# A change to a kernel

A Trainium2 kernel in Tile for eight cores. Each change is traced through the code before it is run; then its result is given, and at the end why.

## The inputs

From the reference program:

~~~python
kernel_name = 'mk_seq_postln_d1_jaxref_r8_a51fd0'
~~~

The reference program's inputs, by name, type and shape, before any split over the cores:

~~~text
L0_attn_x: bfloat16 [4, 1024, 128]
L0_attn_w_aq: bfloat16 [128, 8, 128]
L0_attn_w_ak: bfloat16 [128, 8, 128]
L0_attn_w_av: bfloat16 [128, 8, 128]
L0_attn_w_ao: bfloat16 [8, 128, 128]
L0_ffn_w1_w: bfloat16 [512, 128]
L0_ffn_w1_s: bfloat16 [512]
L0_ffn_w2_w: bfloat16 [512, 128]
L0_ffn_w2_s: bfloat16 [512]
L0_ffn_h1_w: bfloat16 [512, 512]
L0_ffn_h1_s: bfloat16 [512]
L0_ffn_h2_w: bfloat16 [512, 512]
L0_ffn_h2_s: bfloat16 [512]
L0_ffn_w3_w: bfloat16 [128, 512]
L0_ffn_w3_s: bfloat16 [128]
~~~

## The kernel

This version passes the check below.

~~~python
import numpy as np
import ml_dtypes
from contextlib import ExitStack
import concourse.bass as bass
from concourse import mybir
from concourse.libnrt import (
    PhysicalAddress,
    get_dma_mask_from_physical,
    logical_to_physical_core_id,
)
F32 = mybir.dt.float32
BF16 = mybir.dt.bfloat16
ACT = mybir.ActivationFunctionType
ALU = mybir.AluOpType
ENG = mybir.EngineType
NH = 4
T = 1024
EPS = 1e-5
ALL = ("core_a", "core_b", "hbm")
CHUNKS = {"W": (0, 4), "U": (4, 2), "V": (6, 2)}
def input_shard_spec():
    spec = {
        "L0_attn_x": (("core_a", "core_b"), None, None),
        "L0_attn_w_aq": (None, "hbm", None),
        "L0_attn_w_ak": (None, "hbm", None),
        "L0_attn_w_av": (None, "hbm", None),
        "L0_attn_w_ao": ("hbm", None, None),
    }
    for n in ("w1", "w2", "h1", "h2", "w3"):
        spec[f"L0_ffn_{n}_w"] = (ALL, None)
        spec[f"L0_ffn_{n}_s"] = (ALL,)
    return spec
def _tables():
    pos = np.arange(T, dtype=np.float64)
    freq = np.power(10000.0, -np.arange(64, dtype=np.float64) / 64)
    ang = freq[:, None] * pos[None, :]
    cos = np.cos(ang)
    sin = np.sin(ang)
    tab = np.zeros((128, 2, 2, 512), np.float64)
    for half in range(2):
        for row in (0, 64):
            tab[row : row + 64, half, 0] = cos[:, half * 512 : half * 512 + 512]
            tab[row : row + 64, half, 1] = sin[:, half * 512 : half * 512 + 512]
    pair = np.zeros((128, 2, 128))
    for r in range(8):
        for a in range(16):
            pair[r * 16 + a, 0, (r // 2) * 16 + a] = 1
            pair[r * 16 + a, 1, 64 + (r // 2) * 16 + a] = 1
    small = np.concatenate([np.eye(128), pair.reshape(128, 256)], axis=1)
    bf = ml_dtypes.bfloat16
    return np.ascontiguousarray(tab.reshape(128, 2048)).astype(bf), small.astype(bf)
def _score_tiles(q0, nq):
    tiles = []
    cur, width = [], 0
    off = [(J, max(0, J + 1 - q0)) for J in range(q0 + nq - 1)]
    for J, i0 in sorted(off, key=lambda p: p[1]):
        w = (nq - i0) * 128
        for t in tiles:
            if t[1] + w <= 512:
                t[0].append((J, i0, nq - i0, t[1]))
                t[1] += w
                break
        else:
            tiles.append([[(J, i0, nq - i0, 0)], w])
    diag = [(q0 + i, i, 1, i * 128) for i in range(nq)]
    if nq * 128 + tiles[-1][1] <= 512:
        short = tiles.pop()
        tiles.append([diag + [(J, i0, n, c + nq * 128) for J, i0, n, c in short[0]], nq * 128 + short[1]])
    else:
        tiles.append([diag, nq * 128])
    return tiles[-1:] + tiles[:-1]
def kernel(tc, ins, outs):
    nc = tc.nc
    out = outs[0]
    x = ins["L0_attn_x"]
    tab_np, small_np = _tables()
    tab_d = nc.inline_tensor(tab_np, name="rope_tab")
    small_d = nc.inline_tensor(small_np, name="small_tab")
    V, G = nc.vector, nc.gpsimd
    es = ExitStack()
    with es:
        const = es.enter_context(tc.tile_pool(name="const", bufs=1))
        work = es.enter_context(tc.tile_pool(name="work", bufs=2))
        dram = es.enter_context(tc.tile_pool(name="dram", bufs=1, space=bass.MemoryType.DRAM))
        ps_s = es.enter_context(tc.tile_pool(name="ps_s", bufs=2, space=bass.MemoryType.PSUM))
        ps_r = es.enter_context(tc.tile_pool(name="ps_r", bufs=4, space=bass.MemoryType.PSUM))
        rx, snd, fin, gat = {}, {}, {}, {}
        for c, (q0, nq) in CHUNKS.items():
            rx[c] = const.tile([128, nq, 128], BF16, name=f"rx{c}")
            snd[c] = const.tile([128, nq, 128], BF16, name=f"snd{c}")
            fin[c] = const.tile([128, nq // 2, 128], BF16, name=f"fin{c}")
            gat[c] = dram.tile([4, nq * 128, 128], BF16, name=f"gat{c}")
        wmine = const.tile([128, 704], BF16, name="wmine")
        wall = const.tile([128, 8, 704], BF16, name="wall")
        cc = es.enter_context(
            tc.collective(
                replica_groups=[list(range(8))],
                shared_outs=[*(t[:] for t in rx.values()), *(t[:] for t in gat.values()), wall[:]],
                sems=7,
            )
        )
        sem_rx = dict(zip("WUV", cc.sems[0:3]))
        sem_gat = dict(zip("WUV", cc.sems[3:6]))
        sem_w = cc.sems[6]
        small = const.tile([128, 384], BF16, name="small")
        tab = const.tile([128, 2, 2, 512], BF16, name="tab")
        xn = const.tile([128, 8, 128], BF16, name="xn")
        wq = const.tile([128, 512], BF16, name="wq")
        wk = const.tile([128, 512], BF16, name="wk")
        wv = const.tile([128, 512], BF16, name="wv")
        wo = const.tile([128, 4, 128], BF16, name="wo")
        w12 = const.tile([128, 128], BF16, name="w12")
        h12 = const.tile([128, 512], BF16, name="h12")
        w3n = const.tile([16, 512], BF16, name="w3n")
        s12 = const.tile([128, 1], BF16, name="s12")
        sh12 = const.tile([128, 1], BF16, name="sh12")
        s3 = const.tile([16, 1], BF16, name="s3")
        ident = small[:, 0:128]
        xr = x[0].rearrange("(k p) m -> p k m", p=128)
        col = lambda n: ins[f"L0_ffn_{n}_s"][:].rearrange("(p o) -> p o", o=1)
        nc.sync.dma_start(out=xn[:, 0:4], in_=xr[:, 0:4])
        nc.scalar.dma_start(out=small[:, 0:128], in_=small_d[:, 0:128])
        nc.scalar.dma_start(out=wk[:], in_=ins["L0_attn_w_ak"][:].rearrange("m h d -> m (h d)"))
        nc.sync.dma_start(out=wq[:], in_=ins["L0_attn_w_aq"][:].rearrange("m h d -> m (h d)"))
        nc.sync.dma_start(out=tab[:, 0], in_=tab_d[:, 0:1024])
        nc.sync.dma_start(out=wv[:], in_=ins["L0_attn_w_av"][:].rearrange("m h d -> m (h d)"))
        nc.sync.dma_start(out=wo[:], in_=ins["L0_attn_w_ao"][:].rearrange("h d m -> d h m"))
        nc.sync.dma_start(out=xn[:, 4:8], in_=xr[:, 4:8])
        nc.sync.dma_start(out=tab[:, 1], in_=tab_d[:, 1024:2048])
        nc.sync.dma_start(out=h12[0:64], in_=ins["L0_ffn_h1_w"][:])
        nc.sync.dma_start(out=h12[64:128], in_=ins["L0_ffn_h2_w"][:])
        nc.sync.dma_start(out=w12[0:64], in_=ins["L0_ffn_w1_w"][:])
        nc.sync.dma_start(out=w12[64:128], in_=ins["L0_ffn_w2_w"][:])
        nc.sync.dma_start(out=w3n[:], in_=ins["L0_ffn_w3_w"][:])
        nc.sync.dma_start(out=small[:, 128:384], in_=small_d[:, 128:384])
        warm = const.tile([128, 512], BF16, name="warm")
        V.memset(warm[:], 0.0)
        warm_f = const.tile([128, 1], F32, name="warm_f")
        nc.scalar.activation(out=warm_f[:], in_=warm[:, 0:1], func=ACT.Exp)
        mhalf = const.tile([128, 2, 1], F32, name="mhalf")
        G.memset(mhalf[:], -0.5)
        vp = const.tile([128, 8, 4, 130], BF16, name="vp")
        G.memset(vp[:, :, :, 128:130], 1.0)
        with nc.allow_non_contiguous_dma(reason="small scale vectors"):
            G.dma_start(out=s12[0:64], in_=col("w1"))
            G.dma_start(out=s12[64:128], in_=col("w2"))
            G.dma_start(out=sh12[0:64], in_=col("h1"))
            G.dma_start(out=sh12[64:128], in_=col("h2"))
            G.dma_start(out=s3[:], in_=col("w3"))
        def warmup(n):
            pt = ps_s.tile([128, 1024], F32, name="pwarm", tag="s")
            for _ in range(n):
                nc.tensor.matmul(pt[:, 0:512], lhsT=warm[:, 0:128], rhs=warm[:], start=True, stop=True)
        xT = const.tile([128, 1024], BF16, name="xT")
        rot = {
            kind: [const.tile([128, 2, 1024], BF16, name=f"{kind}r{p}") for p in range(2)] for kind in "qk"
        }
        wraw = {"q": wq, "k": wk}
        wvT = const.tile([128, 512], BF16, name="wvT")
        wvo = const.tile([128, 512], BF16, name="wvo")
        def evac(eng, out, in_):
            if eng is V:
                V.tensor_copy(out, in_)
            else:
                nc.scalar.copy(out=out, in_=in_)
        def xpose(hf, eng):
            pt = ps_r.tile([128, 512], BF16, name="pt", tag="r")
            for k in range(4):
                nc.tensor.transpose(pt[:, k * 128 : k * 128 + 128], xn[:, hf * 4 + k, :], ident)
            evac(eng, xT[:, hf * 512 : hf * 512 + 512], pt[:])
        def rope(kind, p, hf, eng=None, eng2=None):
            rhs = xT[:, hf * 512 : hf * 512 + 512]
            ab = work.tile([128, 2, 512], BF16, name="ab", bufs=3)
            t = work.tile([128, 2, 2, 512], BF16, name="ropet", bufs=3)
            def part(eo):
                def go():
                    pr = ps_r.tile([128, 512], F32, name="pr", tag="r")
                    for hh in range(2):
                        c = (2 * p + hh) * 128 + eo * 64
                        nc.tensor.matmul(
                            pr[hh * 64 : hh * 64 + 64, :], lhsT=wraw[kind][:, c : c + 64], rhs=rhs, start=True, stop=True
                        )
                    evac(eng if eo == 0 else eng2, ab[:, eo, :], pr[:])
                    V.tensor_tensor(
                        out=t[:, eo],
                        in0=ab[:, eo, :].rearrange("p (o n) -> p o n", o=1).to_broadcast([128, 2, 512]),
                        in1=tab[:, hf],
                        op=ALU.mult,
                    )
                    if eo == 1:
                        dst = rot[kind][p]
                        c = slice(hf * 512, hf * 512 + 512)
                        V.tensor_tensor(out=dst[:, 0, c], in0=t[:, 0, 0], in1=t[:, 1, 1], op=ALU.subtract)
                        G.tensor_tensor(out=dst[:, 1, c], in0=t[:, 1, 0], in1=t[:, 0, 1], op=ALU.add)
                return go
            return [part(0), part(1)]
        def vprep():
            pt = ps_r.tile([128, 512], BF16, name="pt", tag="r")
            for h in range(4):
                nc.tensor.transpose(pt[:, h * 128 : h * 128 + 128], wv[:, h * 128 : h * 128 + 128], ident)
            nc.scalar.copy(out=wvT[:], in_=pt[:])
        def vprep2():
            pw = ps_r.tile([128, 512], F32, name="pw", tag="r")
            for h in range(4):
                nc.tensor.matmul(
                    pw[:, h * 128 : h * 128 + 128], lhsT=wvT[:, h * 128 : h * 128 + 128], rhs=wo[:, h, :], start=True, stop=True
                )
            nc.scalar.copy(out=wvo[:], in_=pw[:])
        def vproj(k, eng=None):
            def go():
                pv_ = ps_r.tile([128, 512], F32, name="pvp", tag="r")
                nc.tensor.matmul(pv_[:], lhsT=xT[:, k * 128 : k * 128 + 128], rhs=wvo[:], start=True, stop=True)
                evac(eng, vp[:, k, :, 0:128], pv_[:].rearrange("p (h d) -> p h d", h=4))
            return go
        w12s = const.tile([128, 128], BF16, name="w12s")
        h12s = const.tile([128, 512], BF16, name="h12s")
        w3s = const.tile([16, 512], BF16, name="w3s")
        def wscale():
            V.tensor_scalar(out=w12s[:], in0=w12[:], scalar1=s12[:], scalar2=None, op0=ALU.mult)
            for dst, src, sc in ((h12s, h12, sh12), (w3s, w3n, s3)):
                V.tensor_scalar(
                    out=dst[:].rearrange("p (k R j) -> p k R j", k=4, R=8),
                    in0=src[:].rearrange("p (R k j) -> p k R j", k=4, R=8),
                    scalar1=sc[:],
                    scalar2=None,
                    op0=ALU.mult,
                )
        def wpose():
            pt = ps_r.tile([128, 704], BF16, name="ptw", tag="r")
            nc.tensor.transpose(pt[:, 0:128], w12s[:], ident)
            for k in range(4):
                nc.tensor.transpose(pt[:, 128 + k * 128 : 256 + k * 128], h12s[:, k * 128 : k * 128 + 128], ident)
            for k in range(4):
                nc.tensor.transpose(pt[:, 640 + k * 16 : 656 + k * 16], w3s[:, k * 128 : k * 128 + 128], small[0:16, 0:16])
            V.tensor_copy(wmine[:].rearrange("p (j n) -> p n j", j=16), pt[:].rearrange("p (n j) -> p n j", j=16))
            inc = cc.remote_dma_broadcast_einops(wall[:], wmine[:], remote_sem=sem_w, repeat="R p n -> S p R n")
            cc.wait_inc(sem_w, inc, acquire=[wall[:]])
        wallv = wall[:].rearrange("p R (j n) -> p n (R j)", j=16)
        def w_l1(which, c):
            return wallv[:, which * 4 + c, :]
        def w_h(which, k, c):
            return wallv[:, 8 + k * 8 + which * 4 + c, :]
        def w_o(k):
            return wallv[:, 40 + k, :]
        acc = {c: const.tile([128, nq, 128], F32, name=f"acc{c}") for c, (q0, nq) in CHUNKS.items()}
        def attn(c, p):
            q0, nq = CHUNKS[c]
            tiles = _score_tiles(q0, nq)
            P = work.tile([128, 4, 2, 512], BF16, name="P", bufs=2)
            qr, kr = rot["q"][p], rot["k"][p]
            where = {}
            spieces = []
            for n, (items, width) in enumerate(tiles):
                for J, i0, ni, o in items:
                    for i in range(ni):
                        where[J, i0 + i] = (n, o + i * 128)
                def score(n=n, items=items, width=width):
                    ps = ps_s.tile([128, 2, 512], F32, name="ps", tag="s")
                    for J, i0, ni, o in items:
                        for eo in range(2):
                            for hh in range(2):
                                rows = slice(hh * 64, hh * 64 + 64)
                                qc = (q0 + i0) * 128
                                nc.tensor.matmul(
                                    ps[:, hh, o : o + ni * 128],
                                    lhsT=kr[rows, eo, J * 128 : J * 128 + 128],
                                    rhs=qr[rows, eo, qc : qc + ni * 128],
                                    start=(eo == 0),
                                    stop=(eo == 1),
                                )
                    nc.scalar.activation(
                        out=P[:, n, :, 0:width], in_=ps[:, :, 0:width], func=ACT.Exp, scale=1.0 / 128
                    )
                    if n == 0:
                        dg = P[:, n, :, 0 : nq * 128].rearrange("p h (b i) -> p h b i", i=128)
                        G.affine_select(
                            out=dg,
                            in_=dg,
                            pattern=[[0, 2], [0, nq], [1, 128]],
                            compare_op=ALU.is_ge,
                            fill=0.0,
                            base=0,
                            channel_multiplier=-1,
                        )
                spieces.append(score)
            def pvpart(hh, i0):
                def go():
                    pv = ps_r.tile([128, 2, 256], F32, name="pv", tag="r")
                    h = 2 * p + hh
                    for s in range(2):
                        last = q0 + i0 + s
                        for J in range(last + 1):
                            n, o = where[J, i0 + s]
                            nc.tensor.matmul(
                                pv[:, s, 0:129],
                                lhsT=P[:, n, hh, o : o + 128],
                                rhs=vp[:, J, h, 0:129],
                                start=(J == 0),
                                stop=(J == last),
                            )
                    rinv = work.tile([128, 2, 1], F32, name="rinv")
                    V.reciprocal(rinv[:], pv[:, :, 128:129])
                    tmp = work.tile([128, 2, 128], F32, name="tmp", bufs=3)
                    V.tensor_tensor(
                        out=tmp[:], in0=pv[:, :, 0:128], in1=rinv[:].to_broadcast([128, 2, 128]), op=ALU.mult
                    )
                    ac = acc[c][:, i0 : i0 + 2, :]
                    if h == 0:
                        V.scalar_tensor_tensor(
                            out=ac, in0=xn[:, q0 + i0 : q0 + i0 + 2, :], scalar=0.5, in1=tmp[:], op0=ALU.mult, op1=ALU.add
                        )
                    elif h == 3:
                        V.tensor_tensor(out=snd[c][:, i0 : i0 + 2, :], in0=ac, in1=tmp[:], op=ALU.add)
                    else:
                        G.tensor_tensor(out=ac, in0=ac, in1=tmp[:], op=ALU.add)
                return go
            return spieces, [pvpart(hh, i0) for hh in range(2) for i0 in range(0, nq, 2)]
        def a2a(c):
            inc = cc.remote_dma_broadcast_einops(
                rx[c][:], snd[c][:], remote_sem=sem_rx[c], rearrange="R (S a) k m -> S (R a) k m"
            )
            cc.wait_inc(sem_rx[c], inc, acquire=[rx[c][:]])
        def layernorm(src, dst, nt):
            st = work.tile([128, 2, 6], F32, name="st")
            mv = work.tile([128, 2, 2], F32, name="mv")
            for t in range(nt):
                V.bn_stats(out=st[:, t, :], in_=src[:, t, :])
                V.bn_aggr(out=mv[:, t, :], in_=st[:, t, :])
            ve = work.tile([128, 2, 1], F32, name="ve")
            V.tensor_scalar(out=ve[:, 0:nt], in0=mv[:, 0:nt, 1:2], scalar1=EPS, scalar2=None, op0=ALU.add)
            rstd = work.tile([128, 2, 1], F32, name="rstd")
            G.tensor_tensor(out=rstd[:, 0:nt], in0=ve[:, 0:nt], in1=mhalf[:, 0:nt], op=ALU.pow)
            for t in range(nt):
                V.tensor_scalar(
                    out=dst[:, t, :], in0=src[:, t, :], scalar1=mv[:, t, 0:1], scalar2=rstd[:, t, :], op0=ALU.subtract, op1=ALU.mult
                )
        def ffn(c):
            q0, nq = CHUNKS[c]
            nt = nq // 2
            N = nt * 128
            S = {}
            def f_in():
                p1 = ps_r.tile([128, nt, 128], F32, name="p1", tag="r")
                rv = rx[c][:].rearrange("p (t o) m -> p t o m", o=2)
                for o in range(2):
                    nc.tensor.matmul(
                        p1[:], lhsT=small[:, 128 + o * 128 : 256 + o * 128], rhs=rv[:, :, o, :], start=(o == 0), stop=(o == 1)
                    )
                S["y"] = work.tile([128, nt, 128], BF16, name=f"y{c}")
                layernorm(p1, S["y"], nt)
            def f_t():
                pt = ps_r.tile([128, N], BF16, name="pt", tag="r")
                for t in range(nt):
                    nc.tensor.transpose(pt[:, t * 128 : t * 128 + 128], S["y"][:, t, :], ident)
                S["yT"] = work.tile([128, N], BF16, name=f"yT{c}")
                V.tensor_copy(S["yT"][:], pt[:])
                S["h"] = work.tile([128, 4, N], BF16, name=f"h0{c}")
            kk = 4 // nt
            parts = 2 if c == "V" else 1
            step = kk // parts
            def f_l1(k0):
                def go():
                    ab = ps_s.tile([128, 2, kk, N], F32, name="pab", tag="s")
                    for h in range(parts):
                        for which in range(2):
                            for k in range(h * step, h * step + step):
                                nc.tensor.matmul(
                                    ab[:, which, k, :], lhsT=w_l1(which, k0 + k), rhs=S["yT"][:], start=True, stop=True
                                )
                    for h in range(parts):
                        ks = slice(h * step, h * step + step)
                        th = work.tile([128, step, N], F32, name=f"th{step}")
                        nc.scalar.activation(out=th[:], in_=ab[:, 0, ks], func=ACT.Tanh, scale=0.5)
                        V.scalar_tensor_tensor(out=th[:], in0=th[:], scalar=1.0, in1=ab[:, 0, ks], op0=ALU.add, op1=ALU.mult)
                        V.scalar_tensor_tensor(
                            out=S["h"][:, k0 + h * step : k0 + h * step + step, :],
                            in0=th[:],
                            scalar=0.5,
                            in1=ab[:, 1, ks],
                            op0=ALU.mult,
                            op1=ALU.mult,
                        )
                return go
            def f_h(which):
                def go():
                    ph = ps_s.tile([128, 4, N], F32, name="ph", tag="s")
                    hn = work.tile([128, 4, N], BF16, name=f"h{which + 1}{c}")
                    w = 4 // parts
                    def first(o, k):
                        return k == 0 and (parts == 1 or o == 0)
                    def end(o, k):
                        return k == 3 and (parts == 1 or o == 3)
                    for kh in range(parts):
                        for o in range(4):
                            for k in range(kh * w, kh * w + w):
                                nc.tensor.matmul(
                                    ph[:, o, :], lhsT=w_h(which, k, o), rhs=S["h"][:, k, :], start=first(o, k), stop=end(o, k)
                                )
                    for oh in range(parts):
                        os_ = slice(oh * w, oh * w + w)
                        nc.scalar.activation(out=hn[:, os_], in_=ph[:, os_], func=ACT.Gelu)
                    S["h"] = hn
                return go
            def f_out():
                po = ps_r.tile([128, nt, 128], F32, name="po", tag="r")
                for t in range(nt):
                    for k in range(4):
                        nc.tensor.matmul(
                            po[:, t, :], lhsT=S["h"][:, k, t * 128 : t * 128 + 128], rhs=w_o(k), start=(k == 0), stop=(k == 3)
                        )
                z = work.tile([128, nt, 128], F32, name=f"z{c}")
                V.tensor_tensor(out=z[:], in0=po[:], in1=S["y"][:], op=ALU.add)
                layernorm(z, fin[c], nt)
                gather(c)
            return [f_in, f_t, *[f_l1(k0) for k0 in range(0, 4, kk)], f_h(0), f_h(1), f_out]
        def gather(c):
            q0, nq = CHUNKS[c]
            nt = nq // 2
            sem = sem_gat[c]
            for arm in tc.SwitchCoreId([ENG.Pool, ENG.SP]):
                r = arm.logical % 8
                dst_phys = logical_to_physical_core_id(arm.logical - r, arm.node_id_4, trn_type="TRN2")
                pa = PhysicalAddress.from_phys(dst_phys, node_id=arm.node_id_4)
                mask = get_dma_mask_from_physical(arm.pa.phys, dst_phys)
                dv = gat[c][:].rearrange("b (t o c a) m -> c o b a t m", t=nt, o=2, c=8, a=16)[r]
                cc.remote_dma(
                    dv, fin[c][:], remote_sem=sem, pid=pa.pnc, routing_id=pa.rid, dma_engine_mask=mask
                )
                if r == 0:
                    total = 0
                    for rr in range(8):
                        sp = logical_to_physical_core_id(arm.logical + rr, arm.node_id_4, trn_type="TRN2")
                        total += bin(get_dma_mask_from_physical(sp, dst_phys)).count("1")
                    cc.wait_inc(sem, total, acquire=[gat[c][:]])
                    ov = out[:, q0 * 128 : (q0 + nq) * 128, :].rearrange("b (s r) m -> s b (r m)", s=16)
                    iv = gat[c][:].rearrange("b (s r) m -> s b (r m)", s=16)
                    nc.sync.dma_start(out=ov, in_=iv)
        def mix(main, *fillers):
            fill = [f for fs in fillers for f in fs]
            n = len(main)
            done = 0
            for i, m in enumerate(main):
                m()
                want = (len(fill) * (i + 1)) // n
                while done < want:
                    fill[done]()
                    done += 1
        def run(*fs):
            for f in fs:
                f()
        warmup(6)
        xpose(0, None)
        ropes = {(k, p, hf): rope(k, p, hf, None, V if p else None) for hf in range(2) for p in range(2) for k in "kq"}
        (sw0, pw0), (sw1, pw1) = attn("W", 0), attn("W", 1)
        (su0, pu0), (su1, pu1) = attn("U", 0), attn("U", 1)
        (sv0, pv0), (sv1, pv1) = attn("V", 0), attn("V", 1)
        fw, fu, fv = ffn("W"), ffn("U"), ffn("V")
        vps = [vproj(k, (None, V)[k in (5, 7)]) for k in range(8)]
        R = ropes
        run(*R["k", 0, 0], *R["q", 0, 0])
        xpose(1, None)
        vprep()
        run(*R["k", 0, 1])
        vprep2()
        run(R["q", 0, 1][0], sw0[0], R["q", 0, 1][1], vps[0], sw0[1], vps[1], sw0[2], vps[2], vps[3])
        run(R["k", 1, 0][0], su0[0], pw0[0], R["k", 1, 0][1], vps[4], su0[1], pw0[1], R["q", 1, 0][0], su0[2])
        run(R["q", 1, 0][1], vps[5], pw0[2], pw0[3], sw1[0], pu0[0], R["k", 1, 1][0], sw1[1], pu0[1], R["k", 1, 1][1])
        run(sw1[2], sv0[0], vps[6], pw1[0], R["q", 1, 1][0], sv0[1], pw1[1], R["q", 1, 1][1], vps[7], pw1[2], sv0[2], pw1[3])
        a2a("W")
        run(sv0[3], pv0[0], su1[0], wscale, wpose, su1[1], pv0[1], su1[2])
        with tc.manual_schedule(engines={ENG.PE}):
            run(sv1[0], fw[0], pu1[0], sv1[1], pu1[1], sv1[2], fw[1])
            a2a("U")
            run(sv1[3], fw[2], pv1[0], fw[3])
            with tc.high_priority():
                run(pv1[1])
                a2a("V")
            run(fu[0], fw[4], fu[1], fu[2])
            with tc.high_priority():
                fv[0]()
            run(fw[5])
            with tc.high_priority():
                run(*fv[1:3])
            run(fu[3], fw[6])
            with tc.high_priority():
                run(fv[3])
            run(fu[4])
            with tc.high_priority():
                run(fv[4])
            run(fu[5])
            with tc.high_priority():
                run(fv[5])
~~~

## The check

Each version is built for the chip and then run in the instruction-level simulator with its race detector on. The run must end, and the outputs must be finite and agree with the reference within bounds. A version can fail by a data race, a semaphore race, a deadlock, NaN or inf, wrong values, a read of memory that it has not written, or a refusal by the build. The simulator fills memory that was never written with NaN and refuses most reads of bytes that still belong to an earlier tile. Tile gives a tile its slot at its first write; tiles of one tag take their slots in the order in which the code first writes them, while other ready work may be reordered; a deadlock over slots is found when the kernel is built. The race detector takes semaphore waits and drains, with what follows from them, as order. Queue order serves between TensorE's matmuls and transposes, except in the row-tile case below; on another engine it does not order a compute instruction's write after an earlier compute instruction's read, whatever the distance. It also counts as data races, when nothing orders them, two engines on one PSUM bank and 32-partition quadrant, reads included; two matmuls from different row tiles of one tiling mode into one bank and quadrant; and two Pool instructions in which different Q7 cores both read or both write the same 16 partitions, the cores being counted from each operand's start partition. A wait on an engine's compute instruction covers its earlier compute instructions. Most reads of SBUF or PSUM bytes last written under another tensor's name are refused, padding included.

## Change 1, to the kernel above

~~~diff
--- before.py
+++ after.py
@@ -88,20 +88,21 @@
         for c, (q0, nq) in CHUNKS.items():
             rx[c] = const.tile([128, nq, 128], BF16, name=f"rx{c}")
             snd[c] = const.tile([128, nq, 128], BF16, name=f"snd{c}")
-            fin[c] = const.tile([128, nq // 2, 128], BF16, name=f"fin{c}")
-            gat[c] = dram.tile([4, nq * 128, 128], BF16, name=f"gat{c}")
+        for g in range(2):
+            fin[g] = const.tile([128, 2, 128], BF16, name=f"fin{g}")
+            gat[g] = dram.tile([4, 512, 128], BF16, name=f"gat{g}")
         wmine = const.tile([128, 704], BF16, name="wmine")
         wall = const.tile([128, 8, 704], BF16, name="wall")
         cc = es.enter_context(
             tc.collective(
                 replica_groups=[list(range(8))],
                 shared_outs=[*(t[:] for t in rx.values()), *(t[:] for t in gat.values()), wall[:]],
-                sems=7,
+                sems=6,
             )
         )
         sem_rx = dict(zip("WUV", cc.sems[0:3]))
-        sem_gat = dict(zip("WUV", cc.sems[3:6]))
-        sem_w = cc.sems[6]
+        sem_gat = cc.sems[3:5]
+        sem_w = cc.sems[5]
         small = const.tile([128, 384], BF16, name="small")
         tab = const.tile([128, 2, 2, 512], BF16, name="tab")
         xn = const.tile([128, 8, 128], BF16, name="xn")
@@ -119,9 +120,9 @@
         xr = x[0].rearrange("(k p) m -> p k m", p=128)
         col = lambda n: ins[f"L0_ffn_{n}_s"][:].rearrange("(p o) -> p o", o=1)
         nc.sync.dma_start(out=xn[:, 0:4], in_=xr[:, 0:4])
-        nc.scalar.dma_start(out=small[:, 0:128], in_=small_d[:, 0:128])
         nc.scalar.dma_start(out=wk[:], in_=ins["L0_attn_w_ak"][:].rearrange("m h d -> m (h d)"))
-        nc.sync.dma_start(out=wq[:], in_=ins["L0_attn_w_aq"][:].rearrange("m h d -> m (h d)"))
+        nc.sync.dma_start(out=small[:, 0:128], in_=small_d[:, 0:128])
+        nc.scalar.dma_start(out=wq[:], in_=ins["L0_attn_w_aq"][:].rearrange("m h d -> m (h d)"))
         nc.sync.dma_start(out=tab[:, 0], in_=tab_d[:, 0:1024])
         nc.sync.dma_start(out=wv[:], in_=ins["L0_attn_w_av"][:].rearrange("m h d -> m (h d)"))
         nc.sync.dma_start(out=wo[:], in_=ins["L0_attn_w_ao"][:].rearrange("h d m -> d h m"))
@@ -155,7 +156,11 @@
         rot = {
             kind: [const.tile([128, 2, 1024], BF16, name=f"{kind}r{p}") for p in range(2)] for kind in "qk"
         }
-        wraw = {"q": wq, "k": wk}
+        weo = {kind: const.tile([128, 2, 2, 2, 64], BF16, name=f"weo{kind}") for kind in "kq"}
+        for kind, raw in (("k", wk), ("q", wq)):
+            w5 = raw[:].rearrange("m (p hh eo d) -> m p eo hh d", p=2, hh=2, eo=2)
+            for p in range(2):
+                V.tensor_copy(weo[kind][:, p], w5[:, p])
         wvT = const.tile([128, 512], BF16, name="wvT")
         wvo = const.tile([128, 512], BF16, name="wvo")
         def evac(eng, out, in_):
@@ -175,11 +180,9 @@
             def part(eo):
                 def go():
                     pr = ps_r.tile([128, 512], F32, name="pr", tag="r")
-                    for hh in range(2):
-                        c = (2 * p + hh) * 128 + eo * 64
-                        nc.tensor.matmul(
-                            pr[hh * 64 : hh * 64 + 64, :], lhsT=wraw[kind][:, c : c + 64], rhs=rhs, start=True, stop=True
-                        )
+                    nc.tensor.matmul(
+                        pr[:], lhsT=weo[kind][:, p, eo].rearrange("m a d -> m (a d)"), rhs=rhs, start=True, stop=True
+                    )
                     evac(eng if eo == 0 else eng2, ab[:, eo, :], pr[:])
                     V.tensor_tensor(
                         out=t[:, eo],
@@ -410,41 +413,34 @@
                         )
                 z = work.tile([128, nt, 128], F32, name=f"z{c}")
                 V.tensor_tensor(out=z[:], in0=po[:], in1=S["y"][:], op=ALU.add)
-                layernorm(z, fin[c], nt)
-                gather(c)
+                if c == "W":
+                    layernorm(z, fin[0], nt)
+                    gather(0)
+                else:
+                    layernorm(z, fin[1][:, "UV".index(c) : "UV".index(c) + 1, :], 1)
+                    if c == "V":
+                        gather(1)
             return [f_in, f_t, *[f_l1(k0) for k0 in range(0, 4, kk)], f_h(0), f_h(1), f_out]
-        def gather(c):
-            q0, nq = CHUNKS[c]
-            nt = nq // 2
-            sem = sem_gat[c]
+        def gather(g):
+            sem = sem_gat[g]
             for arm in tc.SwitchCoreId([ENG.Pool, ENG.SP]):
                 r = arm.logical % 8
                 dst_phys = logical_to_physical_core_id(arm.logical - r, arm.node_id_4, trn_type="TRN2")
                 pa = PhysicalAddress.from_phys(dst_phys, node_id=arm.node_id_4)
                 mask = get_dma_mask_from_physical(arm.pa.phys, dst_phys)
-                dv = gat[c][:].rearrange("b (t o c a) m -> c o b a t m", t=nt, o=2, c=8, a=16)[r]
+                dv = gat[g][:].rearrange("b (t o c a) m -> c o b a t m", t=2, o=2, c=8, a=16)[r]
                 cc.remote_dma(
-                    dv, fin[c][:], remote_sem=sem, pid=pa.pnc, routing_id=pa.rid, dma_engine_mask=mask
+                    dv, fin[g][:], remote_sem=sem, pid=pa.pnc, routing_id=pa.rid, dma_engine_mask=mask
                 )
                 if r == 0:
                     total = 0
                     for rr in range(8):
                         sp = logical_to_physical_core_id(arm.logical + rr, arm.node_id_4, trn_type="TRN2")
                         total += bin(get_dma_mask_from_physical(sp, dst_phys)).count("1")
-                    cc.wait_inc(sem, total, acquire=[gat[c][:]])
-                    ov = out[:, q0 * 128 : (q0 + nq) * 128, :].rearrange("b (s r) m -> s b (r m)", s=16)
-                    iv = gat[c][:].rearrange("b (s r) m -> s b (r m)", s=16)
+                    cc.wait_inc(sem, total, acquire=[gat[g][:]])
+                    ov = out[:, g * 512 : g * 512 + 512, :].rearrange("b (s r) m -> s b (r m)", s=16)
+                    iv = gat[g][:].rearrange("b (s r) m -> s b (r m)", s=16)
                     nc.sync.dma_start(out=ov, in_=iv)
-        def mix(main, *fillers):
-            fill = [f for fs in fillers for f in fs]
-            n = len(main)
-            done = 0
-            for i, m in enumerate(main):
-                m()
-                want = (len(fill) * (i + 1)) // n
-                while done < want:
-                    fill[done]()
-                    done += 1
         def run(*fs):
             for f in fs:
                 f()
@@ -469,24 +465,21 @@
         a2a("W")
         run(sv0[3], pv0[0], su1[0], wscale, wpose, su1[1], pv0[1], su1[2])
         with tc.manual_schedule(engines={ENG.PE}):
-            run(sv1[0], fw[0], pu1[0], sv1[1], pu1[1], sv1[2], fw[1])
+            run(sv1[0], pu1[0], fw[0], sv1[1], pu1[1])
             a2a("U")
-            run(sv1[3], fw[2], pv1[0], fw[3])
+            run(sv1[2], fw[1], fw[2], sv1[3], fw[3], pv1[0], fu[0])
             with tc.high_priority():
                 run(pv1[1])
                 a2a("V")
-            run(fu[0], fw[4], fu[1], fu[2])
+            run(fw[4], fu[1], fu[2])
             with tc.high_priority():
                 fv[0]()
             run(fw[5])
             with tc.high_priority():
                 run(*fv[1:3])
-            run(fu[3], fw[6])
+            run(fu[3], fw[6], fu[4])
             with tc.high_priority():
                 run(fv[3])
-            run(fu[4])
-            with tc.high_priority():
-                run(fv[4])
             run(fu[5])
             with tc.high_priority():
-                run(fv[5])
+                run(*fv[4:6])
~~~

### Trace

1. Hunks in order.
 - `fin`/`gat`: now keyed by g in {0, 1}, shapes [128,2,128] and [4,512,128].
 - Collective: `sems=6`; `sem_gat = cc.sems[3:5]`, `sem_w = cc.sems[5]`.
 - Loads: `small[:, 0:128]` moves to sync, `wq` to scalar.
 - `weo`: two new const tiles [128,2,2,2,64], filled by four Vector copies from `wk` and `wq`; `wraw` goes.
 - `rope`: one matmul with 128 stationary columns replaces two of 64, into `pr` (tag r).
 - `f_out`: W writes `fin[0]`; U and V each write one slice of `fin[1]`; only V calls `gather(1)`.
 - `gather`: indexed by g, t=2 in the view, output columns g*512 on.
 - `mix` removed; the final PE order is rearranged.

2. Semaphore indices. `sems[0:3]` serves rx, `sems[3:5]` gives two gather semaphores, and `sems[5]` is the weight one: six in all, none shared. `gather(0)` and `gather(1)` each run once, so each semaphore sees one send per core. Rank 0's `total` sums the mask bits of eight senders, and each sender still issues one `cc.remote_dma` per group. The count matches the wait.

3. Weight permutation. Old columns were `c = (2 * p + hh) * 128 + eo * 64`. The view `"m (p hh eo d) -> m p eo hh d"` addresses p*256 + hh*128 + eo*64 + d. At p=0, eo=1, hh=1 that is column 192; the old c is 128+64=192. At p=1, eo=0, hh=1 it is 384, and the old c is 384. The stationary column hh*64+d lands at output partition hh*64+d, which is the former row slice of `pr`. Each element is written once with start=True over 512 fp32 columns, one bank. The product is the same.

4. Legality and writers of `weo`. The copy is [128,2,2,64] bf16, SBUF to SBUF, partition in dim 0. The last two dims of `weo[kind][:, p, eo]` are contiguous, so `"m a d -> m (a d)"` is a valid [128,128] operand. Both p slices are written for each kind before any rope is traced, and those writes depend on the loads of `wk` and `wq`. Growth is 2 KiB per partition. Swapping load queues leaves the tracked dependencies on the tiles in place, and `ident` still comes from `small[:, 0:128]`.

5. Could the wider matmul create a row-tile conflict? `pr` now uses all 128 contraction rows, as before; only its column tiling went. The 64-row matmuls in `score` write `ps[:, hh, ...]`, where one hh spans 512 fp32, so hh=0 and hh=1 sit in different banks. Tag s holds two slots of two banks and tag r four of one: eight banks, no sharing. That closes it.

6. Does the merged gather map tokens correctly? After the pair sum, partition is o*64 + b*16 + a and the block is 2t+o. The view gives token t*256 + o*128 + c*16 + a. For group 0, t=0,1 covers blocks 0..3 of W. For group 1, U (q0=4) is in slice 0: t=0, o=0/1 is output token 512+0 or 512+128, blocks 4 and 5. V (q0=6) is in slice 1: 512+256 and 512+384, blocks 6 and 7. Last element: t=1, o=1, c=7, a=15 gives 256+128+112+15=511, inside 512. The `out` slice for g=1 is 512:1024. The [2,4,16,2,128] against [128,2,128] pairing is the one the W chunk used with nt=2.

7. Is `fin[1]` complete when sent? `"UV".index(c)` gives slice 0:1 for U and 1:2 for V; `layernorm(..., 1)` runs only t=0 and writes `dst[:, 0, :]` of that slice. The U write is traced in `fu[5]`, and `gather(1)` is traced in `fv[5]`, later. High priority can move ready work, but the remote DMA reads the whole tile and so depends on both writes. No half is unwritten or unordered.

8. Coverage of the new order. W has seven pieces (two `f_l1`, since kk=2), U and V six. Listed: fw[0]; fw[1], fw[2], fw[3]; fw[4]; fw[5]; fw[6]. For U: fu[0]; fu[1], fu[2]; fu[3]; fu[4]; fu[5]. For V: fv[0]; fv[1:3]; fv[3]; fv[4:6]. Each runs once, and each `S["h"]` is consumed in order. For scores, sv1[0], [1], [2], [3] all precede pv1[0] and pv1[1]; pu1[0] and pu1[1] precede `a2a("U")`; pv1[1] precedes `a2a("V")`. The h=2 accumulate precedes the h=3 write of `snd`.

9. Slots of tag P, bufs=2. First writes run W0, U0, W1, V0, U1, V1. V1 at sv1[0] needs V0 released, and pv0[0] and pv0[1] are before it; U1 is read by pu1 while V1 is live, two slots. No piece needs a third.

10. Slots of tags s and r under the fixed PE order. Tag s: sv1[0], sv1[1], sv1[2], fw[2], sv1[3], fw[3], fw[4], fu[2], fw[5], fv[2], fu[3], fu[4], fv[3], fv[4]. Each tile is filled by one piece and drained by Scalar or Vector work needing no later PE piece, so two suffice. Tag r near the moved piece: pu1[0], fw[0], pu1[1], fw[1], pv1[0], fu[0], pv1[1]. pv1[1] reuses a slot whose readers (reciprocal and multiply, or layernorm) wait on no later matmul. Tags th2 and th4 are drained within their piece.

11. Could fu[0] before pv1[1] close a cross-core cycle? It waits for every core's U send, which depends on pu1[1], earlier in PE order on every core, and on nothing of V. If `gather(0)` on rank 0 holds Pool and SP, it needs the peers' W results; those need the W and weight exchanges, whose sends precede their waits. All cores share one issue order, so a V wait standing ahead of a gather has its V send ahead too. No cycle appears.

12. Removed lines. `mix` has no caller, `wraw` no remaining reader, and no loop reads the old `gat["W"]` keys; `shared_outs` takes `gat.values()`, now two tiles. The waits dropped are those of the third gather, whose buffer went with it.

13. Weighing. No fault was found. The riskiest new access is the `gather(1)` read of `fin[1]`, written in halves by two chunks; its full-tile source `fin[g][:]`, traced after both layernorms, closes it. The next risk is the changed PE order, closed by the slot walk. A small doubt remains over builder behaviour around slots. The forecast is a pass.

Verdict before the run: it passes the check (chance of passing: 88 in 100).

### Result

The version passed the check.

## Why change 1 passed

A near version read memory that it had not written, or went out of bounds:

~~~text
concourse.bass_interp.WorkerFailure: Worker process crashed during simulation: 2 (exit code 1), 3 (exit code 1), 4 (exit code 1), 5 (exit code 1), 6 (exit code 1), 7 (exit code 1), 8 (exit code 1)
Worker 2 raised RuntimeError: Attempt to read data for sbuf tensor P_217 (id: 69) accessed memory that's potentially conflicting with
- P_216 (line 252, id: 68)
(The other workers' errors are in this exception's `raised`, and on stderr.)
~~~

From that version to this one:

~~~diff
--- before.py
+++ after.py
@@ -468,5 +468,5 @@
             run(sv1[0], pu1[0], fw[0], sv1[1], pu1[1])
             a2a("U")
-            run(sv1[2], fw[1], pv1[0], fw[2], sv1[3], fw[3], fu[0])
+            run(sv1[2], fw[1], fw[2], sv1[3], fw[3], pv1[0], fu[0])
             with tc.high_priority():
                 run(pv1[1])
~~~

The place most easily broken is chunk V's probability tile P for heads 2 and 3.

`_score_tiles(6, 2)` returns four tiles:
- Tile 0 holds the diagonals and J=6 (384 columns).
- Tiles 1, 2 and 3 hold J=0,1, then J=2,3, then J=4,5 (512 columns each).

Only `sv1[3]` writes `P[:, 3]`. `pv1[0]` loops J from 0 to 6 for s=0 and to 7 for s=1, so both rows read tile 3.

The near version ran `pv1[0]` before `sv1[3]`. This one has `fw[2], sv1[3], fw[3], pv1[0]`, so the bytes are written under this tile's name before they are read.

The near message refuses a read of P_217 over bytes of P_216. The message names no instruction. Likely P_217 is V's second P and P_216 its first, left in the slot: first-write order with bufs=2, and releases in the printed order, put V's second tile where the first had been.

The deciding rule comes from the check's text and the message: most reads of bytes that still belong to an earlier tile are refused. That Tile cannot depend on a write traced later follows from its tracking through access history. The simulator pass settles nothing about the chip.

The trace in hindsight. Step 8 decided it: the four score pieces "all precede pv1[0] and pv1[1]", which is the order the near version broke. It did not say that tile 3 carries J=4 and J=5, nor that `pv1[0]` reads them, and step 13 ranked the `fin[1]` halves as the riskiest access instead. The pass settles, for the build and simulator, step 10's slot walk and step 11's cross-core doubt; there `cc.wait_inc` itself holds no engine, and rank 0's output DMA, reading `gat[g]`, waits for the count.

To carry over. When attention pieces are reordered, compute which score tile each value product reads from the tile packing, and check that every piece writing those tiles comes earlier in the tracing order.
